# A change to a kernel

A Trainium2 kernel in raw Bass. Each change is traced through the code before it is run; then its result is given, and at the end why.

## The inputs

From the reference program:

~~~python
kernel_name = 'mk_perceiver_d1_seqx_r4_1ae3d5'
~~~

The reference program's inputs, by name, type and shape:

~~~text
x: float32 [2, 64, 256]
ctx_1024: float32 [2, 1024, 256]
L0_xattn_Wq: float32 [256, 1024]
L0_xattn_Wkv: float32 [256, 2048]
L0_xattn_null_key: float32 [64]
L0_xattn_null_value: float32 [64]
L0_xattn_Wout: float32 [1024, 256]
L0_xattn_bout: float32 [256]
L0_attn_Wq: float32 [256, 256]
L0_attn_Wk: float32 [256, 256]
L0_attn_Wv: float32 [256, 512]
L0_attn_Wg: float32 [256, 512]
L0_attn_Wgk1: float32 [256, 16]
L0_attn_Wgk2: float32 [16, 256]
L0_attn_bgk2: float32 [256]
L0_attn_Wo: float32 [512, 256]
L0_attn_g_norm_weight: float32 [128]
L0_ffn_wg: float32 [256, 8]
L0_ffn_fc1_w: float32 [8, 1024, 256]
L0_ffn_fc1_b: float32 [8, 1024]
L0_ffn_fc2_w: float32 [8, 1024, 256]
L0_ffn_fc2_b: float32 [8, 256]
L0_ffn_ln_gamma: float32 [256]
L0_ffn_ln_beta: float32 [256]
~~~

## The kernel

This version passes the check below. Parts that the changes do not touch are left out, as marked.

~~~python
from contextlib import ExitStack
import numpy as np
import concourse.bass as bass
from concourse import mybir
F32 = mybir.dt.float32
F32R = mybir.dt.float32r
BF16 = mybir.dt.bfloat16
F16 = mybir.dt.float16
U32 = mybir.dt.uint32
ALU = mybir.AluOpType
ACT = mybir.ActivationFunctionType
AX = mybir.AxisListType
P = 128
B, S, D = 2, 64, 256
NK = 1024
H, DH = 16, 64
INNER = H * DH
DC = D // P
CK = 256
NC = NK // CK
KT = CK // P
G = 2
HG = H // G
PG = HG // 2
NPAIR = H // 2
PK = PG // KT
LH, LDK, LDV, LR = 4, 64, 128, 16
UNIT = 1024.0
SCORE_SCALE = DH ** -0.5 / UNIT ** 2
LEVELS = [32, 16, 8, 4, 2, 1]
NL = len(LEVELS)
GATE_NORM = 16.0
E, FH = 8, 1024
FC = FH // P
N_TOK = B * S
CAP = 2 * int(1.25 * ((N_TOK + E - 1) // E))
SLOTS = 64
LN_EPS = 1e-5
GATE_EPS = 1.1920929e-07
assert B * S == P and CAP <= SLOTS
C_EYE, C_ONES, C_STRICT, C_IOTA8, C_FIRST, C_MASK, C_DECAY, C_SLOT = 0, 128, 256, 384, 392, 400, 784, 1552
C_WIDTH = C_SLOT + E * SLOTS
def shape_constants():
    c = np.zeros((P, C_WIDTH), np.float32)
    t = np.arange(P)
    c[:, C_EYE:C_EYE + P] = np.eye(P)
    c[:, C_STRICT:C_STRICT + P] = t[:, None] < t[None, :]
    c[:, C_ONES:C_ONES + P] = 1.0
    c[:, C_IOTA8:C_IOTA8 + E] = np.arange(E)
    c[:, C_FIRST:C_FIRST + E] = np.arange(E) * SLOTS + 1
    for n, half in enumerate(LEVELS):
        block, right = t // (2 * half), t // half % 2 == 1
        edge = block * 2 * half + half
        cols = t[right]
        same = block[:, None] == block[None, cols]
        c[:, C_MASK + n * 64:C_MASK + (n + 1) * 64] = same & ~right[:, None]
        u, at = t[:, None], t[None, :]
        in_right = (u >= edge[None, :]) & (u <= at)
        in_left = (u > at) & (u < edge[None, :])
        c[:, C_DECAY + n * P:C_DECAY + (n + 1) * P] = np.where(right[None, :], in_right, in_left)
    c[:, C_SLOT:] = np.arange(1, E * SLOTS + 1)
    return c
def block_kernel(nc, a, out):
    with ExitStack() as whole:
        def sem(name):
            return whole.enter_context(nc.semaphore(name))
        def alloc(stack, name, shape, dt=F32):
            return stack.enter_context(nc.sbuf_tensor(name, shape, dt))
        ps = whole.enter_context(nc.psum_tensor("ps", [P, 8, 512], F32))
        def keep(name, shape, dt=F32):
            return alloc(whole, name, shape, dt)
        const = keep("const", [P, C_WIDTH])
        eye = const[:, C_EYE:C_EYE + P]
        strict = const[:, C_STRICT:C_STRICT + P]
        ones = const[:, C_ONES:C_ONES + P]
        iota8 = const[:, C_IOTA8:C_IOTA8 + E]
        first_slot = const[:, C_FIRST:C_FIRST + E]
        slot_no = const[:, C_SLOT:C_SLOT + E * SLOTS]
        minus_half = keep("minus_half", [P, LH])
        warmer = keep("warmer", [P, 512], BF16)
        strict_b = keep("strict_b", [P, P], BF16)
        ones_b = keep("ones_b", [P, P], BF16)
        x0 = keep("x0", [P, D])
        x1 = keep("x1", [P, D])
        x2 = keep("x2", [P, D])
        xn = keep("xn", [P, D])
        xnT = keep("xnT", [P, DC, P])
# ... lines 88 to 91 left out
        stat = keep("stat", [P, 4, 16])
        w_lq = keep("w_lq", [P, DC, LH * LDK])
        w_lk = keep("w_lk", [P, DC, LH * LDK])
        w_lv = keep("w_lv", [P, DC, LH * LDV])
        w_lg = keep("w_lg", [P, DC, LH * LDV])
# ... lines 97 to 102 left out
        attn_a = ExitStack()
# ... lines 104 to 113 left out
        NE = 4
# ... lines 115 to 118 left out
        null_k = alloc(attn_a, "null_k", [P, P])
        null_kt = alloc(attn_a, "null_kt", [P, P])
        qT = alloc(attn_a, "qT", [P, NPAIR, P])
        alloc(attn_a, "rest_of_seven_experts", [P, 5888])
        attn_b = ExitStack()
        w_v = alloc(attn_b, "w_v", [P, DC, INNER])
        w_out = alloc(attn_b, "w_out", [P, FC, D])
# ... lines 126 to 138 left out
        lin = ExitStack()
        lqT = alloc(lin, "lqT", [P, 2, 2, P])
        lkT = alloc(lin, "lkT", [P, 2, P])
        lowT = alloc(lin, "lowT", [32, P])
        gate = alloc(lin, "gate", [P, 4, LH * LDK])
        lv = alloc(lin, "lv", [P, LH * LDV])
        silu = alloc(lin, "silu", [P, 2, LH * LDV])
        decay_p1 = alloc(lin, "decay_p1", [P, 4, P])
        decay_rest = alloc(lin, "decay_rest", [P, 2, NL - 4, P])
        kx = alloc(lin, "kx", [P, 2, NL, P])
        qx = alloc(lin, "qx", [P, 2, NL, 2, P])
        att = alloc(lin, "att", [P, LH, P])
        lo = qx[:].rearrange("p j n r t -> p (j n r t)").rearrange("p (k d) -> p k d", d=LH * LDV)
        loT = decay_p1
        lstat = alloc(lin, "lstat", [P, 4, LH])
        lin.close()
        moe = whole
        top = alloc(moe, "top", [P, E])
# ... lines 157 to 178 left out
        ld_x = sem("ld_x")
        ld_eye = sem("ld_eye")
        ld_const = sem("ld_const")
        null_sums = sem("null_sums")
        null_values = sem("null_values")
        half_ready = sem("half_ready")
        warmer_ready = sem("warmer_ready")
# ... lines 186 to 199 left out
        rstd_ready = sem("rstd_ready")
        xn_ready = sem("xn_ready")
        xnT_psum = sem("xnT_psum")
# ... lines 203 to 242 left out
        qk_ready = sem("qk_ready")
        v_psum = sem("v_psum")
        v_ready = sem("v_ready")
        g_psum = sem("g_psum")
        gln_ready = sem("gln_ready")
        g_ready = sem("g_ready")
        dec_psum = sem("dec_psum")
        dec_ready = sem("dec_ready")
        dec_copy = sem("dec_copy")
        lk_ready = sem("lk_ready")
        gtanh_ready = sem("gtanh_ready")
        kx_ready = sem("kx_ready")
        kx_pool = sem("kx_pool")
        gain_ready = sem("gain_ready")
        own_psum = sem("own_psum")
        qx_ready = sem("qx_ready")
        lev_psum = sem("lev_psum")
        att_ready = sem("att_ready")
        lo_psum = sem("lo_psum")
        sq_ready = sem("sq_ready")
        ms_ready = sem("ms_ready")
        lr_ready = sem("lr_ready")
        lo_ready = sem("lo_ready")
# ... lines 266 to 293 left out
        NU = len(units)
        STEPS = NU * KT
        AHEAD = KT + 1
        def mix_bank(half, g):
            return 2 * half + g
        K_BANK, S_BANK = 4, 6
        NULL_BANK = (3, 0)
        Y_BANK = (2, 5)
        def den_bank(g):
            return (4, 6)[g]
        def value_bank(g):
            return (5, 7)[g]
        def w_k_piece(w, i):
            return w[:, i // KT, :, (i % KT) * PK * P:(i % KT + 1) * PK * P]
        block = whole.enter_context(nc.Block())
        @block.sync
        def _(sp):
            def load_ctxT(n):
                if n >= 2:
                    if n == 2:
                        sp.wait_ge(first_ready, 1)
                    else:
                        sp.wait_ge(ctxT_ready, n - 2)
                cols = slice(n * CK, (n + 1) * CK)
                sp.dma_start(stage_t[:, n % 2], a["ctxT"][:, cols].rearrange("(c p) n -> p c n", p=P)).then_inc(ld_ctxT[n], 16)
            def load_ctx(n):
                if n >= 2:
                    sp.wait_ge(ctx_ready, n - 1)
                rows = slice(n * CK, (n + 1) * CK)
                sp.dma_start(stage_n[:, n % 2], a["ctx"][rows].rearrange("(t p) d -> p t d", p=P)).then_inc(ld_ctx[n], 16)
            def load_wk(i):
                sp.dma_start(w_k_piece(w_k_stage, i),
                             a["Wkv"][:, i * PK * P:(i + 1) * PK * P].rearrange("(c p) n -> p c n", p=P)).then_inc(ld_wk[i], 16)
            def chunked(name, p=P):
                return a[name].rearrange("(c p) n -> p c n", p=p)
            def in_each_row(name):
                return a[name].rearrange("(o d) -> o d", o=1).broadcast_to([P, a[name].shape[0]])
            sp.dma_start(x0[:], a["x"]).then_inc(ld_x, 16)
            sp.dma_start(const[:, 0:C_STRICT], a["const"][:, 0:C_STRICT]).then_inc(ld_eye, 16)
            load_wk(0)
            load_ctxT(0)
            for half in range(2):
                cols = slice(half * 512, (half + 1) * 512)
                sp.dma_start(w_q[:, :, cols], chunked("Wq")[:, :, cols]).then_inc(ld_wq[half], 16)
            load_wk(1)
            sp.dma_start(null_k[:], a["null_k"]).then_inc(ld_null, 16)
# ... lines 340 to 343 left out
            load_ctxT(1)
            load_ctx(1)
            sp.dma_start(const[:, C_STRICT:], a["const"][:, C_STRICT:]).then_inc(ld_const, 16)
            sp.dma_start(bout[:], in_each_row("bout")).then_inc(ld_small, 16)
            sp.dma_start(gamma[:], in_each_row("gamma")).then_inc(ld_small, 16)
            sp.dma_start(beta[:], in_each_row("beta")).then_inc(ld_small, 16)
            sp.dma_start(gnorm[:], in_each_row("gnorm")).then_inc(ld_small, 16)
            sp.dma_start(b1[:], a["b1"]).then_inc(ld_small, 16)
            def spread_queries(g):
                sp.wait_ge(q_low, g + 1)
                for r in range(2):
                    for half in range(2):
                        sp.dma_start(q_two[64 * half:64 * half + 64, g, r],
                                     q_split[64 * r:64 * r + 64, g]).then_inc(ld_q[g], 16)
            spread_queries(0)
            spread_queries(1)
            for e in range(E):
                half = SLOTS * (e % 2)
                sp.dma_start(b2[half:half + SLOTS, e // 2, :],
                             a["b2"][e:e + 1, :].broadcast_to([SLOTS, D])).then_inc(ld_small, 16)
            sp.dma_start(w_v[:], a["Wkv"][:, INNER:2 * INNER].rearrange("(c p) n -> p c n", p=P)).then_inc(ld_wv, 16)
            sp.dma_start(w_out[:], chunked("Wout")).then_inc(ld_wv, 16)
# ... lines 366 to 378 left out
            for e in range(E):
# ... lines 380 to 384 left out
                if e == 2:
                    sp.wait_ge(mix_done, STEPS)
                    sp.wait_ge(esum_ready, STEPS)
                if e == 7:
                    sp.wait_ge(wo_psum, 1)
                sp.dma_start(w1[e][:], a["fc1T"][e].rearrange("(c p) n -> p c n", p=P)).then_inc(ld_exp[e], 16)
                sp.dma_start(w2[e][:], a["fc2"][e].rearrange("(c p) n -> p c n", p=P)).then_inc(ld_exp[e], 16)
# ... lines 392 to 395 left out
        def _(pool):
            nc.gpsimd.memset(warmer[:], 0.5).then_inc(warmer_ready, 1)
            nc.gpsimd.memset(minus_half[:], -0.5).then_inc(half_ready, 1)
            pool.wait_ge(half_ready, 1)
            def low_part(dst, full, high):
                return nc.gpsimd.tensor_tensor(dst, full, high.bitcast(F32), ALU.subtract)
            def low_wk(i):
                pool.wait_ge(wk_high, i + 1)
                low_part(w_k_piece(w_k_l, i), w_k_piece(w_k_stage, i), w_k_piece(w_k_h, i)).then_inc(wk_ready[i], 1)
            def low_ctxT(n):
                pool.wait_ge(ctxT_high, n)
                low_part(ctxT_l[:, n % 2], stage_t[:, n % 2], ctxT_h[:, n % 2]).then_inc(ctxT_ready, 1)
            def low_ctx(n):
                pool.wait_ge(ctx_high, n + 1)
                low_part(ctx_l[:, n % 2], stage_n[:, n % 2], ctx_h[:, n % 2]).then_inc(ctx_ready, 1)
            for n in range(3):
                pool.wait_ge(var_ready, n + 1)
                nc.gpsimd.tensor_tensor(stat[:, n, 9:10], stat[:, n, 8:9], minus_half[:, 0:1], ALU.pow).then_inc(rstd_ready, 1)
                if n == 0:
# ... lines 415 to 421 left out
                    for r in range(2):
                        row = slice(64 * r, 64 * r + 1)
                        heads = ex_sum[row].rearrange("p (j r) b q -> p r j (b q)", r=2)[:, r]
                        nc.gpsimd.tensor_copy(heads, null_ex[row]).then_inc(null_sums, 1)
                    pool.wait_ge(null_sums, 2)
                    low_ctx(0)
                    for n in range(1, B * NC):
                        low_ctx(n)
                        if n + 1 < B * NC:
                            low_ctxT(n + 1)
                    pool.wait_ge(ld_null_v, 16)
                    nc.gpsimd.tensor_scalar(null_ex[:], null_ex[:], null_v[:], None, ALU.mult).then_inc(null_values, 1)
                    pool.wait_ge(ld_const, 16)
                    nc.gpsimd.tensor_copy(strict_b[:], strict).then_inc(triangle_ready, 1)
                    nc.gpsimd.tensor_copy(ones_b[:], ones).then_inc(triangle_ready, 1)
                    pool.wait_ge(wo_psum, 1)
                    nc.gpsimd.memset(lowT[:], 1.0).then_inc(zero_ready, 1)
                    nc.gpsimd.memset(lqT[:], 0.0).then_inc(zero_ready, 1)
                if n == 1:
                    pool.wait_ge(lk_ready, 1)
                    for pair, first, last in ((1, 0, 4), (0, 4, NL), (1, 4, NL)):
                        pool.wait_ge(dec_copy, 1 if first == 0 else 2)
                        dec = decay_p1[:] if first == 0 else decay_rest[:, pair]
                        nc.gpsimd.tensor_tensor(kx[:, pair, first:last], dec,
                                                lkT[:, pair].unsqueeze(1).broadcast_to([P, last - first, P]),
                                                ALU.mult).then_inc(kx_pool, 1)
                    pool.wait_ge(ms_ready, 1)
                    nc.gpsimd.tensor_tensor(lstat[:, 2], lstat[:, 1], minus_half[:], ALU.pow).then_inc(lr_ready, 1)
                if n == 2:
                    nc.gpsimd.memset(hT[:], 0.0).then_inc(zero_ready, 1)
            pool.wait_ge(var_ready, 4)
            nc.gpsimd.tensor_tensor(stat[:, 3, 9:10], stat[:, 3, 8:9], minus_half[:, 0:1], ALU.pow).then_inc(rstd_ready, 1)
        @block.scalar
        def _(act):
            seq = [0]
            def link(ins):
                seq[0] += 1
                ins.then_inc(act_seq, 1)
                act.wait_ge(act_seq, seq[0])
            def copy(dst, src, done):
                nc.scalar.activation(dst, src, ACT.Copy).then_inc(done, 1)
            def split_wk(i):
                act.wait_ge(ld_wk[i], 16)
                copy(w_k_piece(w_k_h, i), w_k_piece(w_k_stage, i), wk_high)
# ... lines 466 to 516 left out
            link(nc.scalar.activation(gate[:, 1], gate[:, 0], ACT.Exp, scale=-1.0))
            nc.scalar.activation(gate[:, 2], gate[:, 1], ACT.Ln, bias=1.0).then_inc(gln_ready, 1)
            act.wait_ge(qk_psum, 1)
            copy(lkT[:], ps[:, 5, 0:2 * P].rearrange("p (j t) -> p j t", j=2), lk_ready)
            def decay_exp(dst, bank, done):
                nc.scalar.activation(dst, ps[:, bank], ACT.Exp, scale=1.0 / GATE_NORM).then_inc(done, 1)
            act.wait_ge(dec_psum, 1)
            decay_exp(ps[:, 6], 6, dec_ready)
            act.wait_ge(dec_psum, 2)
            decay_exp(decay_p1[:].rearrange("p l t -> p (l t)"), 7, dec_copy)
            decay_exp(ps[:, 7], 7, dec_ready)
            act.wait_ge(dec_psum, 3)
            decay_exp(decay_rest[:].rearrange("p j l t -> p (j l t)"), 2, dec_copy)
            decay_exp(ps[:, 2], 2, dec_ready)
            act.preload_act_table_set("exp_and_others")
            act.wait_ge(v_psum, 1)
            copy(lv[:], ps[:, 4], v_ready)
            act.wait_ge(g_psum, 1)
            nc.scalar.activation(silu[:, 0], ps[:, 5], ACT.Tanh, scale=0.5).then_inc(gtanh_ready, 1)
            for h in range(LH):
                act.wait_ge(lo_psum, h // 2 + 1)
                nc.scalar.activation(lo[:, 0, h * LDV:(h + 1) * LDV],
                                     ps[:, 2 + h // 2, (h % 2) * LDV:(h % 2 + 1) * LDV], ACT.Square,
                                     accum_out=lstat[:, 0, h:h + 1]).then_inc(sq_ready, 1)
            for half in range(2):
                act.wait_ge(loT_psum, half + 1)
                copy(loT[:, 2 * half:2 * half + 2], ps[:, 6 + half, 0:2 * P].rearrange("p (c t) -> p c t", t=P), loT_ready)
            act.wait_ge(xnT_psum, 3)
            copy(xnT[:], ps[:, 0, 0:DC * P].rearrange("p (c t) -> p c t", c=DC), xnT_ready)
            act.wait_ge(below_ready, 1)
# ... lines 547 to 568 left out
        def _(dve):
            V = nc.vector
            seq = [0]
            def link(ins):
                seq[0] += 1
                ins.then_inc(dve_seq, 1)
                dve.wait_ge(dve_seq, seq[0])
            def norm_stats(n, src):
                link(V.bn_stats(stat[:, n, 0:6], src))
                link(V.bn_aggr(stat[:, n, 6:8], stat[:, n, 0:6]))
                V.tensor_scalar(stat[:, n, 8:9], stat[:, n, 7:8], LN_EPS, None, ALU.add).then_inc(var_ready, 1)
            def normalise(n, dst, src):
                dve.wait_ge(rstd_ready, n + 1)
                return V.tensor_scalar(dst, src, stat[:, n, 6:7], stat[:, n, 9:10], ALU.subtract, ALU.mult)
            def low_part(dst, full, high):
                return V.tensor_tensor(dst, full, high.bitcast(F32), ALU.subtract)
            def split_wk(i):
                dve.wait_ge(wk_high, i + 1)
                low_part(w_k_piece(w_k_l, i), w_k_piece(w_k_stage, i), w_k_piece(w_k_h, i)).then_inc(wk_ready[i], 1)
            def high_ctxT(n):
                dve.wait_ge(ld_ctxT[n], 16)
                if n >= 2:
                    dve.wait_ge(k_psum, G * KT * (n - 1))
                V.tensor_copy(ctxT_h[:, n % 2], stage_t[:, n % 2]).then_inc(ctxT_high, 1)
            def high_ctx(n):
                dve.wait_ge(ld_ctx[n], 16)
                if n >= 2:
                    dve.wait_ge(mix_done, G * KT * (n - 1))
                V.tensor_copy(ctx_h[:, n % 2], stage_n[:, n % 2]).then_inc(ctx_high, 1)
            def split_queries(g):
                dve.wait_ge(q_tanh, g + 1)
                full = qT[:, PG * g:PG * (g + 1)]
                V.tensor_scalar(q_split[:, g, 0], full, UNIT, None, ALU.mult).then_inc(q_high, 1)
                dve.wait_ge(q_high, g + 1)
                V.scalar_tensor_tensor(out=q_split[:, g, 1], in0=full, scalar=UNIT, in1=q_split[:, g, 0], op0=ALU.mult,
                                       op1=ALU.subtract).then_inc(q_low, 1)
            def low_keys(kp):
                u, i = divmod(kp, KT)
                for r in range(2):
                    mine, other = slice(64 * r, 64 * r + 64), slice(64 - 64 * r, 128 - 64 * r)
                    dve.wait_ge(k_high, 2 * kp + r + 1)
                    V.scalar_tensor_tensor(out=keys[other, u % 2, PK * i:PK * (i + 1), r],
                                           in0=ps[mine, K_BANK + kp % 2].rearrange("p (j n) -> p j n", j=PK), scalar=UNIT,
                                           in1=keys[mine, u % 2, PK * i:PK * (i + 1), r], op0=ALU.mult,
                                           op1=ALU.subtract).then_inc(k_ready, 1)
            def evacuate(u):
                b, c, g = units[u]
                dve.wait_ge(mix_done, KT * (u + 1))
                for half in range(DC):
                    V.tensor_copy(mixT[:, half, HG * g:HG * (g + 1), b, :],
                                  ps[:, mix_bank(half, g)].rearrange("p (h q) -> p h q", q=S)).then_inc(mixT_ready, 1)
            def add_to_sum(s):
                b, c, g = units[s // KT]
                total = ex_sum[:, HG * g:HG * (g + 1), b, :]
                if s == 0:
                    dve.wait_ge(null_sums, 2)
                else:
                    dve.wait_ge(esum_ready, s)
                V.tensor_tensor(total, total, ps[:, S_BANK + s % 2].rearrange("p (h q) -> p h q", q=S),
                                ALU.add).then_inc(esum_ready, 1)
# ... lines 629 to 672 left out
            for g in range(G):
# ... lines 674 to 677 left out
                dve.wait_ge(share_ready, g + 1)
                V.tensor_tensor(mine, mine, share[:, g], ALU.mult).then_inc(o_ready, 1)
            dve.wait_ge(wo_psum, 1)
            norm_stats(1, ps[:, 2, 0:D])
            normalise(1, xn[:], ps[:, 2, 0:D]).then_inc(xn_ready, 1)
            V.tensor_copy(x1[:], ps[:, 2, 0:D]).then_inc(x1_ready, 1)
            dve.wait_ge(low_psum, 1)
            dve.wait_ge(zero_ready, 3)
            V.tensor_copy(lowT[0:LR], ps[0:LR, 3, 0:P]).then_inc(low_ready, 1)
            queries = ps[:, 1, 0:2 * P].rearrange("p (j t) -> p j t", j=2)
            def scaled_queries(r):
                rows = slice(64 * r, 64 * r + 64)
                V.tensor_scalar(lqT[rows, :, r, :], queries[rows], LDK ** -0.5, None, ALU.mult).then_inc(qk_ready, 1)
            dve.wait_ge(gln_ready, 1)
            V.scalar_tensor_tensor(out=gate[:, 3], in0=ps[:, 3, D:2 * D], scalar=0.0, in1=gate[:, 2], op0=ALU.min,
                                   op1=ALU.subtract).then_inc(g_ready, 1)
            dve.wait_ge(qk_psum, 1)
            scaled_queries(0)
            scaled_queries(1)
            dve.wait_ge(qk_ready, 2)
            dve.wait_ge(lk_ready, 1)
            def decayed_queries(pair, first, dec):
                count = dec.shape[1]
                V.tensor_tensor(qx[:, pair, first:first + count], dec.unsqueeze(2).broadcast_to([P, count, 2, P]),
                                lqT[:, pair].unsqueeze(1).broadcast_to([P, count, 2, P]), ALU.mult).then_inc(qx_ready, 1)
            def in_bank(bank):
                return ps[:, bank].rearrange("p (l t) -> p l t", t=P)
            dve.wait_ge(dec_ready, 1)
            V.tensor_tensor(kx[:, 0, 0:4], in_bank(6), lkT[:, 0].unsqueeze(1).broadcast_to([P, 4, P]),
                            ALU.mult).then_inc(kx_ready, 1)
            decayed_queries(0, 0, in_bank(6))
            dve.wait_ge(dec_ready, 2)
            decayed_queries(1, 0, in_bank(7))
            dve.wait_ge(dec_ready, 3)
            decayed_queries(0, 4, in_bank(2)[:, 0:2])
            decayed_queries(1, 4, in_bank(2)[:, 2:4])
            dve.wait_ge(own_psum, 1)
            V.tensor_tensor(att[:], ps[:, 0].rearrange("p (h t) -> p h t", t=P), eye.unsqueeze(1).broadcast_to([P, LH, P]),
                            ALU.mult).then_inc(att_ready, 1)
            for n, half in enumerate(LEVELS):
                dve.wait_ge(lev_psum, 1 + n // 2)
                at = 256 * (n % 2)
                src = ps[:, (1, 6, 7)[n // 2], at:at + 256].rearrange("p (h m l) -> p h m l", h=LH, l=half)
                mask = const[:, C_MASK + 64 * n:C_MASK + 64 * n + 64].bitcast(U32).rearrange("p (m l) -> p m l", l=half)
                mask = mask.unsqueeze(1).broadcast_to([P, LH, 64 // half, half])
                dst = att[:].rearrange("p h (m w l) -> p h m w l", w=2, l=half)[:, :, :, 1, :]
                dve.wait_ge(att_ready, n + 1)
                V.copy_predicated(dst, mask, src).then_inc(att_ready, 1)
            dve.wait_ge(gtanh_ready, 1)
            link(V.scalar_tensor_tensor(out=silu[:, 1], in0=silu[:, 0], scalar=1.0, in1=ps[:, 5], op0=ALU.add,
                                        op1=ALU.mult))
            V.tensor_tensor(lo[:, 1].rearrange("p (h d) -> p h d", d=LDV),
                            silu[:, 1].rearrange("p (h d) -> p h d", d=LDV),
                            gnorm[:].unsqueeze(1).broadcast_to([P, LH, LDV]), ALU.mult).then_inc(gain_ready, 1)
            dve.wait_ge(sq_ready, 4)
            V.tensor_scalar(lstat[:, 1], lstat[:, 0], 4.0 / LDV, 4.0 * LN_EPS, ALU.mult, ALU.add).then_inc(ms_ready, 1)
            dve.wait_ge(lr_ready, 1)
            dve.wait_ge(gain_ready, 1)
            for h in range(LH):
                V.scalar_tensor_tensor(out=lo[:, 2, h * LDV:(h + 1) * LDV],
                                       in0=ps[:, 2 + h // 2, (h % 2) * LDV:(h % 2 + 1) * LDV],
                                       scalar=lstat[:, 2, h:h + 1], in1=lo[:, 1, h * LDV:(h + 1) * LDV],
                                       op0=ALU.mult, op1=ALU.mult).then_inc(lo_ready, 1)
            dve.wait_ge(lw_psum, 1)
            norm_stats(2, ps[:, 4, 0:D])
            normalise(2, xn[:], ps[:, 4, 0:D]).then_inc(xn_ready, 1)
            V.tensor_tensor(x2[:], ps[:, 4, 0:D], beta[:], ALU.add).then_inc(x2_ready, 1)
            dve.wait_ge(xn_ready, 3)
            link(V.tensor_copy(xn_h[:], xn[:]))
            low_part(xn_l[:], xn[:], xn_h[:]).then_inc(xn_split, 1)
            dve.wait_ge(rl_psum, 1)
            logits = ps[:, 1, 0:E]
            link(V.max(top[:], logits))
            link(V.max_index(top_idx[:], top[:], logits))
            V.tensor_tensor(pick[:], iota8.unsqueeze(1).broadcast_to([P, 2, E]),
                            top_idx[:, 0:2].unsqueeze(2).broadcast_to([P, 2, E]), ALU.is_equal).then_inc(pick_ready, 1)
            V.tensor_scalar(below[:], top[:], top[:, 0:1], None, ALU.subtract).then_inc(below_ready, 1)
            dve.wait_ge(loc_psum, 1)
            places = ps[:, 2, 0:2 * E].rearrange("p (k e) -> p k e", k=2)
# ... lines 757 to 764 left out
            def one_hot(cols):
                link(V.tensor_scalar(onehot[:, cols], slot_no[:, cols], slot[:, 0:1], None, ALU.is_equal))
                V.scalar_tensor_tensor(out=onehot[:, cols], in0=slot_no[:, cols], scalar=slot[:, 1:2],
                                       in1=onehot[:, cols].bitcast(F32), op0=ALU.is_equal, op1=ALU.add).then_inc(oh_ready, 1)
# ... lines 769 to 778 left out
            def gated_one_hot():
                for k in range(2):
                    ins = V.tensor_scalar(gated[:, k], slot_no, slot[:, k:k + 1], gates[:, k:k + 1], ALU.is_equal,
                                          ALU.mult)
                link(ins)
                V.tensor_tensor(gated[:, 0], gated[:, 0], gated[:, 1], ALU.add).then_inc(gated_ready, 1)
# ... lines 785 to 802 left out
            def rows_out(n):
                dve.wait_ge(y_psum, n + 1)
                if n >= 2:
                    dve.wait_ge(c_psum, n - 1)
                V.scalar_tensor_tensor(out=ysb[:, n % 2], in0=ps[:, Y_BANK[n % 2], 0:D], scalar=0.5, in1=b2[:, n],
                                       op0=ALU.mult, op1=ALU.add).then_inc(y_ready, 1)
# ... lines 809 to 826 left out
        def _(pe):
            MM = nc.tensor.matmul
            def warm(n, bank):
                for _ in range(n):
                    MM(ps[:, bank], warmer[:, 0:P], warmer[:], start=True, stop=True)
            def transpose_xn(n):
                pe.wait_ge(xn_ready, n + 1)
                for c in range(DC):
                    last = nc.tensor.transpose(ps[:, 0, c * P:(c + 1) * P], xn[:, c * P:(c + 1) * P], eye)
                last.then_inc(xnT_psum, 1)
            def split_product(dst, lhs, rhs, start, stop):
                parts = [(0, 0), (0, 1), (1, 0)]
                for m, (i, j) in enumerate(parts):
                    last = MM(dst, lhs[i], rhs[j], start=start and m == 0, stop=stop and m == len(parts) - 1)
                return last
# ... lines 842 to 889 left out
            def denominators(g):
                pe.wait_ge(esum_ready, STEPS - (G - 1 - g) * KT)
                for j in range(PG):
                    for r in range(2):
                        h = HG * g + 2 * j + r
                        last = MM(ps[64 * r:64 * r + 64, den_bank(g), j * P:(j + 1) * P], ones[:, 0:DH],
                                  ex_sum[:, h].rearrange("p b q -> p (b q)"), start=True, stop=True)
                last.then_inc(den_psum, 1)
# ... lines 898 to 910 left out
            def output(g):
                if g == 0:
                    pe.wait_ge(x0_ready, 1)
                    pe.wait_ge(mixT_last, DC)
                    MM(ps[:, 2, 0:D], eye, x0[:], start=True, stop=False)
                pe.wait_ge(o_ready, g + 1)
                for n in range(4 * g, 4 * g + 4):
                    last = MM(ps[:, 2, 0:D], mixedT[:, n], w_out[:, n], start=False, stop=n == FC - 1)
                if g == G - 1:
                    last.then_inc(wo_psum, 1)
# ... lines 921 to 942 left out
            LAG = 2
# ... lines 944 to 960 left out
            output(0)
            output(1)
            warm(10, 7)
            transpose_xn(1)
            warm(2, 7)
            pe.wait_ge(xnT_ready, 2)
            pe.wait_ge(ld_lin, 16 * 8)
# ... lines 968 to 971 left out
            def query_or_key(w, weight, j):
                for c in range(DC):
                    last = MM(ps[:, (1, 5)[w], j * P:(j + 1) * P], weight[:, c, j * P:(j + 1) * P],
                              xnT[:, c], start=c == 0, stop=c == DC - 1)
                return last
            query_or_key(0, w_lq, 0)
            pe.wait_ge(low_ready, 1)
            MM(ps[:, 3, D:2 * D], lowT[0:LR + 1], w_gk2[0:LR + 1], start=True, stop=True).then_inc(logit_psum, 1)
            query_or_key(0, w_lq, 1)
            query_or_key(1, w_lk, 0)
            query_or_key(1, w_lk, 1).then_inc(qk_psum, 1)
            pe.wait_ge(g_ready, 1)
            for pair in range(2):
                MM(ps[:, 6 + pair], gate[:, 3, pair * P:(pair + 1) * P], const[:, C_DECAY:C_DECAY + 4 * P], start=True,
                   stop=True).then_inc(dec_psum, 1)
            for pair in range(2):
                last = MM(ps[:, 2, 2 * pair * P:2 * (pair + 1) * P], gate[:, 3, pair * P:(pair + 1) * P],
                          const[:, C_DECAY + 4 * P:C_DECAY + NL * P], start=True, stop=True)
            last.then_inc(dec_psum, 1)
            pe.wait_ge(qk_ready, 2)
            pe.wait_ge(lk_ready, 1)
            for pair in range(2):
                last = MM(ps[:, 0, 2 * pair * P:2 * (pair + 1) * P], lkT[:, pair], lqT[:, pair], start=True, stop=True)
            last.then_inc(own_psum, 1)
            def level(pair, n):
                half, at = LEVELS[n], 256 * (n % 2) + 128 * pair
                right = qx[:, pair, n].rearrange("p r (m w l) -> p r m w l", w=2, l=half)[:, :, :, 1, :]
                return MM(ps[:, (1, 6, 7)[n // 2], at:at + 128], kx[:, pair, n], right, start=True, stop=True)
            pe.wait_ge(kx_ready, 1)
            pe.wait_ge(qx_ready, 1)
            for n in range(4):
                level(0, n)
            MM(ps[:, 4], xnT[:, 0], w_lv[:, 0], start=True, stop=False)
            MM(ps[:, 4], xnT[:, 1], w_lv[:, 1], start=False, stop=True).then_inc(v_psum, 1)
            pe.wait_ge(kx_pool, 1)
            pe.wait_ge(qx_ready, 2)
            for n in range(4):
                last = level(1, n)
                if n % 2:
                    last.then_inc(lev_psum, 1)
            MM(ps[:, 5], xnT[:, 0], w_lg[:, 0], start=True, stop=False)
            for pair in range(2):
                pe.wait_ge(kx_pool, 2 + pair)
                pe.wait_ge(qx_ready, 3 + pair)
                for n in range(4, NL):
                    last = level(pair, n)
            last.then_inc(lev_psum, 1)
            MM(ps[:, 5], xnT[:, 1], w_lg[:, 1], start=False, stop=True).then_inc(g_psum, 1)
            pe.wait_ge(v_ready, 1)
            for h in range(LH):
                pe.wait_ge(att_ready, NL + 1)
                last = MM(ps[:, 2 + h // 2, (h % 2) * LDV:(h % 2 + 1) * LDV], att[:, h], lv[:, h * LDV:(h + 1) * LDV],
                          start=True, stop=True)
                if h % 2:
                    last.then_inc(lo_psum, 1)
            pe.wait_ge(x1_ready, 1)
            MM(ps[:, 4, 0:D], eye, x1[:], start=True, stop=False)
            warm(6, 0)
            for h in range(LH):
                pe.wait_ge(lo_ready, h + 1)
                last = nc.tensor.transpose(ps[:, 6 + h // 2, (h % 2) * P:(h % 2 + 1) * P], lo[:, 2, h * P:(h + 1) * P], eye)
                if h % 2:
                    last.then_inc(loT_psum, 1)
            for h in range(LH):
# ... lines 1036 to 1054 left out
            def dispatch(dst, c, cols):
                MM(dst, xn_h[:, c * P:(c + 1) * P], onehot[:, cols], start=True, stop=False)
                return MM(dst, xn_l[:, c * P:(c + 1) * P], onehot[:, cols], start=False, stop=True)
# ... lines 1058 to 1064 left out
            def up(n):
                for j in range(2):
                    pe.wait_ge(ld_exp[2 * n + j], 32)
                for half in range(2):
                    if n:
                        pe.wait_ge(hid_ready, 2 * (n - 1) + half + 1)
                    for c in range(DC):
                        for j in range(2):
                            e = 2 * n + j
                            last = MM(ps[SLOTS * j:SLOTS * (j + 1), half], xd[:, c, e * SLOTS:(e + 1) * SLOTS],
                                      w1[e][:, c, half * 512:(half + 1) * 512], start=c == 0, stop=c == DC - 1)
                    last.then_inc(f1_psum, 1)
            def turn(n):
                for half in range(2):
                    pe.wait_ge(hid_ready, 2 * n + half + 1)
                    if n:
                        pe.wait_ge(hu_ready, 2 * (n - 1) + half + 1)
                    for c in range(4):
                        last = nc.tensor.transpose(ps[:, 6 + half, c * P:(c + 1) * P],
                                                   hid[:, (4 * half + c) * P:(4 * half + c + 1) * P], eye)
                    last.then_inc(hidT_psum, 1)
            def down(n):
                pe.wait_ge(hT_ready, 2 * n + 2)
                if n >= 2:
                    pe.wait_ge(y_ready, n - 1)
                for c in range(FC):
                    for j in range(2):
                        last = MM(ps[SLOTS * j:SLOTS * (j + 1), Y_BANK[n % 2], 0:D], hT[:, n % 2, c, j], w2[2 * n + j][:, c],
                                  start=c == 0, stop=c == FC - 1)
                last.then_inc(y_psum, 1)
            def combine(n):
                pe.wait_ge(y_ready, n + 1)
                if n == 0:
                    pe.wait_ge(gatedT_ready, 1)
                MM(ps[:, 4, 0:D], gatedT[:, n], ysb[:, n % 2], start=False, stop=n == E // 2 - 1).then_inc(c_psum, 1)
# ... lines 1100 to 1123 left out
_PLAIN = {
# ... lines 1125 to 1129 left out
def kernel(**inputs):
# ... lines 1131 to 1133 left out
    arrays = {short: v[name] for short, name in _PLAIN.items()}
# ... lines 1135 to 1141 left out
    for r in range(2):
        null_k[DH * r:DH * (r + 1), DH * r:DH * (r + 1)] = v["L0_xattn_null_key"][:, None]
    arrays["null_k"], arrays["null_v"] = null_k, np.tile(v["L0_xattn_null_value"], 2)[:, None]
    arrays["const"] = shape_constants()
    nc = _bacc.Bacc("TRN2", target_bir_lowering=False, num_devices=1)
    feed, a = {}, {}
    for name, x in arrays.items():
        feed[f"in_{name}"] = x = np.ascontiguousarray(x)
        a[name] = nc.dram_tensor(f"in_{name}", x.shape, mybir.dt.from_np(x.dtype), kind="ExternalInput").ap()
    out = nc.dram_tensor("out_x", (P, D), F32, kind="ExternalOutput").ap()
# ... lines 1152 to 1155 left out
~~~

## The check

Each version is built for the chip and then run in the instruction-level simulator with its race detector on. The run must end, and the outputs must be finite and agree with the reference within bounds. A version can fail by a data race, a semaphore race, a deadlock, NaN or inf, wrong values, a read of memory that it has not written, or a refusal by the build. The simulator fills memory that was never written with NaN and refuses most reads of bytes that still belong to an earlier tile.

## Change 1, to the kernel above

~~~diff
--- before.py
+++ after.py
@@ -38,10 +38,12 @@
 LN_EPS = 1e-5
 GATE_EPS = 1.1920929e-07
 assert B * S == P and CAP <= SLOTS
-C_EYE, C_ONES, C_STRICT, C_IOTA8, C_FIRST, C_MASK, C_DECAY, C_SLOT = 0, 128, 256, 384, 392, 400, 784, 1552
-C_WIDTH = C_SLOT + E * SLOTS
+C_EYE, C_ONES, C_STRICT, C_IOTA8, C_FIRST, C_MASK, C_SLOT = 0, 128, 256, 384, 392, 400, 784
+C_HEAD = C_SLOT + E * SLOTS
+C_WIDTH = C_HEAD + 2
 def shape_constants():
     c = np.zeros((P, C_WIDTH), np.float32)
+    reach = np.zeros((P, NL * P), np.float32)
     t = np.arange(P)
     c[:, C_EYE:C_EYE + P] = np.eye(P)
     c[:, C_STRICT:C_STRICT + P] = t[:, None] < t[None, :]
@@ -57,9 +59,11 @@
         u, at = t[:, None], t[None, :]
         in_right = (u >= edge[None, :]) & (u <= at)
         in_left = (u > at) & (u < edge[None, :])
-        c[:, C_DECAY + n * P:C_DECAY + (n + 1) * P] = np.where(right[None, :], in_right, in_left)
-    c[:, C_SLOT:] = np.arange(1, E * SLOTS + 1)
-    return c
+        reach[:, n * P:(n + 1) * P] = np.where(right[None, :], in_right, in_left)
+    c[:, C_SLOT:C_HEAD] = np.arange(1, E * SLOTS + 1)
+    for r in range(2):
+        c[64 * r:64 * r + 64, C_HEAD + r] = 1.0
+    return c, reach
 def block_kernel(nc, a, out):
     with ExitStack() as whole:
         def sem(name):
@@ -76,10 +80,12 @@
         iota8 = const[:, C_IOTA8:C_IOTA8 + E]
         first_slot = const[:, C_FIRST:C_FIRST + E]
         slot_no = const[:, C_SLOT:C_SLOT + E * SLOTS]
+        head_ones = const[:, C_HEAD:C_HEAD + 2]
         minus_half = keep("minus_half", [P, LH])
         warmer = keep("warmer", [P, 512], BF16)
         strict_b = keep("strict_b", [P, P], BF16)
         ones_b = keep("ones_b", [P, P], BF16)
+        decay_mask = keep("decay_mask", [P, NL * P], F32R)
         x0 = keep("x0", [P, D])
         x1 = keep("x1", [P, D])
         x2 = keep("x2", [P, D])
@@ -119,7 +125,8 @@
         null_k = alloc(attn_a, "null_k", [P, P])
         null_kt = alloc(attn_a, "null_kt", [P, P])
         qT = alloc(attn_a, "qT", [P, NPAIR, P])
-        alloc(attn_a, "rest_of_seven_experts", [P, 5888])
+        mask_stage = alloc(attn_a, "mask_stage", [P, NL * P])
+        alloc(attn_a, "rest_of_seven_experts", [P, 5120])
         attn_b = ExitStack()
         w_v = alloc(attn_b, "w_v", [P, DC, INNER])
         w_out = alloc(attn_b, "w_out", [P, FC, D])
@@ -141,8 +148,12 @@
         lkT = alloc(lin, "lkT", [P, 2, P])
         lowT = alloc(lin, "lowT", [32, P])
         gate = alloc(lin, "gate", [P, 4, LH * LDK])
+        gate_h = alloc(lin, "gate_h", [P, LH * LDK], F32R)
+        gate_l = alloc(lin, "gate_l", [P, LH * LDK], F32R)
+        own_scale = alloc(lin, "own_scale", [P, LH])
         lv = alloc(lin, "lv", [P, LH * LDV])
         silu = alloc(lin, "silu", [P, 2, LH * LDV])
+        own = silu[:, 1, 0:2 * P].rearrange("p (j t) -> p j t", j=2)
         decay_p1 = alloc(lin, "decay_p1", [P, 4, P])
         decay_rest = alloc(lin, "decay_rest", [P, 2, NL - 4, P])
         kx = alloc(lin, "kx", [P, 2, NL, P])
@@ -150,6 +161,8 @@
         att = alloc(lin, "att", [P, LH, P])
         lo = qx[:].rearrange("p j n r t -> p (j n r t)").rearrange("p (k d) -> p k d", d=LH * LDV)
         loT = decay_p1
+        turn_o = kx[:, 0, 0:LH]
+        turn_x = att[:, 0]
         lstat = alloc(lin, "lstat", [P, 4, LH])
         lin.close()
         moe = whole
@@ -179,6 +192,7 @@
         ld_x = sem("ld_x")
         ld_eye = sem("ld_eye")
         ld_const = sem("ld_const")
+        ld_reach = sem("ld_reach")
         null_sums = sem("null_sums")
         null_values = sem("null_values")
         half_ready = sem("half_ready")
@@ -255,6 +269,15 @@
         kx_pool = sem("kx_pool")
         gain_ready = sem("gain_ready")
         own_psum = sem("own_psum")
+        own_ready = sem("own_ready")
+        own_scaled = sem("own_scaled")
+        own_written = sem("own_written")
+        coarse_ready = sem("coarse_ready")
+        g_high = sem("g_high")
+        g_low = sem("g_low")
+        mask_ready = sem("mask_ready")
+        turn_ready = sem("turn_ready")
+        lo_turn = sem("lo_turn")
         qx_ready = sem("qx_ready")
         lev_psum = sem("lev_psum")
         att_ready = sem("att_ready")
@@ -344,6 +367,7 @@
             load_ctxT(1)
             load_ctx(1)
             sp.dma_start(const[:, C_STRICT:], a["const"][:, C_STRICT:]).then_inc(ld_const, 16)
+            sp.dma_start(mask_stage[:], a["reach"]).then_inc(ld_reach, 16)
             sp.dma_start(bout[:], in_each_row("bout")).then_inc(ld_small, 16)
             sp.dma_start(gamma[:], in_each_row("gamma")).then_inc(ld_small, 16)
             sp.dma_start(beta[:], in_each_row("beta")).then_inc(ld_small, 16)
@@ -385,6 +409,7 @@
                 if e == 2:
                     sp.wait_ge(mix_done, STEPS)
                     sp.wait_ge(esum_ready, STEPS)
+                    sp.wait_ge(mask_ready, 1)
                 if e == 7:
                     sp.wait_ge(wo_psum, 1)
                 sp.dma_start(w1[e][:], a["fc1T"][e].rearrange("(c p) n -> p c n", p=P)).then_inc(ld_exp[e], 16)
@@ -434,11 +459,18 @@
                     pool.wait_ge(ld_const, 16)
                     nc.gpsimd.tensor_copy(strict_b[:], strict).then_inc(triangle_ready, 1)
                     nc.gpsimd.tensor_copy(ones_b[:], ones).then_inc(triangle_ready, 1)
+                    pool.wait_ge(ld_reach, 16)
+                    nc.gpsimd.tensor_copy(decay_mask[:], mask_stage[:]).then_inc(mask_ready, 1)
                     pool.wait_ge(wo_psum, 1)
                     nc.gpsimd.memset(lowT[:], 1.0).then_inc(zero_ready, 1)
                     nc.gpsimd.memset(lqT[:], 0.0).then_inc(zero_ready, 1)
                 if n == 1:
                     pool.wait_ge(lk_ready, 1)
+                    for r in range(2):
+                        rows = slice(64 * r, 64 * r + 64)
+                        pool.wait_ge(qk_ready, r + 1)
+                        nc.gpsimd.tensor_tensor(own[rows], lqT[rows, :, r, :], lkT[rows], ALU.mult).then_inc(own_ready, 1)
+                        pool.wait_ge(own_ready, r + 1)
                     for pair, first, last in ((1, 0, 4), (0, 4, NL), (1, 4, NL)):
                         pool.wait_ge(dec_copy, 1 if first == 0 else 2)
                         dec = decay_p1[:] if first == 0 else decay_rest[:, pair]
@@ -528,9 +560,21 @@
             act.wait_ge(dec_psum, 3)
             decay_exp(decay_rest[:].rearrange("p j l t -> p (j l t)"), 2, dec_copy)
             decay_exp(ps[:, 2], 2, dec_ready)
+            act.wait_ge(own_psum, 1)
+            copy(own_scale[:], ps[:, 0, 0:LH], own_scaled)
+            act.wait_ge(own_scaled, 1)
+            for h in range(LH):
+                nc.scalar.activation(att[:, h], eye, ACT.Copy, scale=own_scale[:, h:h + 1]).then_inc(own_written, 1)
             act.preload_act_table_set("exp_and_others")
             act.wait_ge(v_psum, 1)
             copy(lv[:], ps[:, 4], v_ready)
+            act.wait_ge(lev_psum, 1)
+            act.wait_ge(own_written, LH)
+            half = LEVELS[0]
+            for left in range(0, P, 2 * half):
+                rows, right = slice(left, left + half), slice(left + half, left + 2 * half)
+                src = ps[rows, 1, 0:256].rearrange("p (h t) -> p h t", h=LH)
+                copy(att[rows, :, right], src[:, :, left // 2:left // 2 + half], coarse_ready)
             act.wait_ge(g_psum, 1)
             nc.scalar.activation(silu[:, 0], ps[:, 5], ACT.Tanh, scale=0.5).then_inc(gtanh_ready, 1)
             for h in range(LH):
@@ -679,7 +723,9 @@
                 V.tensor_tensor(mine, mine, share[:, g], ALU.mult).then_inc(o_ready, 1)
             dve.wait_ge(wo_psum, 1)
             norm_stats(1, ps[:, 2, 0:D])
-            normalise(1, xn[:], ps[:, 2, 0:D]).then_inc(xn_ready, 1)
+            V.tensor_scalar(xn[:], ps[:, 2, 0:D], stat[:, 1, 6:7], None, ALU.subtract).then_inc(xn_ready, 1)
+            dve.wait_ge(rstd_ready, 2)
+            V.tensor_scalar(turn_x, eye, stat[:, 1, 9:10], None, ALU.mult).then_inc(turn_ready, 1)
             V.tensor_copy(x1[:], ps[:, 2, 0:D]).then_inc(x1_ready, 1)
             dve.wait_ge(low_psum, 1)
             dve.wait_ge(zero_ready, 3)
@@ -689,8 +735,12 @@
                 rows = slice(64 * r, 64 * r + 64)
                 V.tensor_scalar(lqT[rows, :, r, :], queries[rows], LDK ** -0.5, None, ALU.mult).then_inc(qk_ready, 1)
             dve.wait_ge(gln_ready, 1)
-            V.scalar_tensor_tensor(out=gate[:, 3], in0=ps[:, 3, D:2 * D], scalar=0.0, in1=gate[:, 2], op0=ALU.min,
-                                   op1=ALU.subtract).then_inc(g_ready, 1)
+            for dst, done in ((gate_h, g_high), (gate[:, 3], g_ready)):
+                V.scalar_tensor_tensor(out=dst[:], in0=ps[:, 3, D:2 * D], scalar=0.0, in1=gate[:, 2], op0=ALU.min,
+                                       op1=ALU.subtract).then_inc(done, 1)
+            dve.wait_ge(g_high, 1)
+            dve.wait_ge(g_ready, 1)
+            low_part(gate_l[:], gate[:, 3], gate_h[:]).then_inc(g_low, 1)
             dve.wait_ge(qk_psum, 1)
             scaled_queries(0)
             scaled_queries(1)
@@ -711,17 +761,17 @@
             dve.wait_ge(dec_ready, 3)
             decayed_queries(0, 4, in_bank(2)[:, 0:2])
             decayed_queries(1, 4, in_bank(2)[:, 2:4])
-            dve.wait_ge(own_psum, 1)
-            V.tensor_tensor(att[:], ps[:, 0].rearrange("p (h t) -> p h t", t=P), eye.unsqueeze(1).broadcast_to([P, LH, P]),
-                            ALU.mult).then_inc(att_ready, 1)
-            for n, half in enumerate(LEVELS):
+            dve.wait_ge(coarse_ready, P // (2 * LEVELS[0]))
+            for n in range(1, NL):
+                half = LEVELS[n]
                 dve.wait_ge(lev_psum, 1 + n // 2)
                 at = 256 * (n % 2)
                 src = ps[:, (1, 6, 7)[n // 2], at:at + 256].rearrange("p (h m l) -> p h m l", h=LH, l=half)
                 mask = const[:, C_MASK + 64 * n:C_MASK + 64 * n + 64].bitcast(U32).rearrange("p (m l) -> p m l", l=half)
                 mask = mask.unsqueeze(1).broadcast_to([P, LH, 64 // half, half])
                 dst = att[:].rearrange("p h (m w l) -> p h m w l", w=2, l=half)[:, :, :, 1, :]
-                dve.wait_ge(att_ready, n + 1)
+                if n > 1:
+                    dve.wait_ge(att_ready, n - 1)
                 V.copy_predicated(dst, mask, src).then_inc(att_ready, 1)
             dve.wait_ge(gtanh_ready, 1)
             link(V.scalar_tensor_tensor(out=silu[:, 1], in0=silu[:, 0], scalar=1.0, in1=ps[:, 5], op0=ALU.add,
@@ -729,15 +779,16 @@
             V.tensor_tensor(lo[:, 1].rearrange("p (h d) -> p h d", d=LDV),
                             silu[:, 1].rearrange("p (h d) -> p h d", d=LDV),
                             gnorm[:].unsqueeze(1).broadcast_to([P, LH, LDV]), ALU.mult).then_inc(gain_ready, 1)
-            dve.wait_ge(sq_ready, 4)
+            dve.wait_ge(gain_ready, 1)
+            for half in range(2):
+                cols = slice(2 * half * LDV, 2 * (half + 1) * LDV)
+                dve.wait_ge(lo_psum, half + 1)
+                dve.wait_ge(sq_ready, 2 * (half + 1))
+                V.tensor_tensor(lo[:, 2, cols], ps[:, 2 + half, 0:2 * LDV], lo[:, 1, cols], ALU.mult).then_inc(lo_ready, 1)
             V.tensor_scalar(lstat[:, 1], lstat[:, 0], 4.0 / LDV, 4.0 * LN_EPS, ALU.mult, ALU.add).then_inc(ms_ready, 1)
             dve.wait_ge(lr_ready, 1)
-            dve.wait_ge(gain_ready, 1)
             for h in range(LH):
-                V.scalar_tensor_tensor(out=lo[:, 2, h * LDV:(h + 1) * LDV],
-                                       in0=ps[:, 2 + h // 2, (h % 2) * LDV:(h % 2 + 1) * LDV],
-                                       scalar=lstat[:, 2, h:h + 1], in1=lo[:, 1, h * LDV:(h + 1) * LDV],
-                                       op0=ALU.mult, op1=ALU.mult).then_inc(lo_ready, 1)
+                V.tensor_scalar(turn_o[:, h], eye, lstat[:, 2, h:h + 1], None, ALU.mult).then_inc(lo_turn, 1)
             dve.wait_ge(lw_psum, 1)
             norm_stats(2, ps[:, 4, 0:D])
             normalise(2, xn[:], ps[:, 4, 0:D]).then_inc(xn_ready, 1)
@@ -961,7 +1012,11 @@
             output(0)
             output(1)
             warm(10, 7)
-            transpose_xn(1)
+            pe.wait_ge(xn_ready, 2)
+            pe.wait_ge(turn_ready, 1)
+            for c in range(DC):
+                last = MM(ps[:, 0, c * P:(c + 1) * P], xn[:, c * P:(c + 1) * P], turn_x, start=True, stop=True)
+            last.then_inc(xnT_psum, 1)
             warm(2, 7)
             pe.wait_ge(xnT_ready, 2)
             pe.wait_ge(ld_lin, 16 * 8)
@@ -980,18 +1035,26 @@
             query_or_key(0, w_lq, 1)
             query_or_key(1, w_lk, 0)
             query_or_key(1, w_lk, 1).then_inc(qk_psum, 1)
-            pe.wait_ge(g_ready, 1)
+            def decay_part(part, pair, dst, cols, start, stop):
+                return MM(dst, part[:, pair * P:(pair + 1) * P], decay_mask[:, cols], start=start, stop=stop,
+                          skip_group_check=True)
+            near, far = slice(0, 4 * P), slice(4 * P, NL * P)
+            pe.wait_ge(mask_ready, 1)
+            pe.wait_ge(g_high, 1)
             for pair in range(2):
-                MM(ps[:, 6 + pair], gate[:, 3, pair * P:(pair + 1) * P], const[:, C_DECAY:C_DECAY + 4 * P], start=True,
-                   stop=True).then_inc(dec_psum, 1)
+                decay_part(gate_h, pair, ps[:, 6 + pair], near, True, False)
+            pe.wait_ge(g_low, 1)
             for pair in range(2):
-                last = MM(ps[:, 2, 2 * pair * P:2 * (pair + 1) * P], gate[:, 3, pair * P:(pair + 1) * P],
-                          const[:, C_DECAY + 4 * P:C_DECAY + NL * P], start=True, stop=True)
+                decay_part(gate_l, pair, ps[:, 6 + pair], near, False, True).then_inc(dec_psum, 1)
+            for part in (gate_h, gate_l):
+                for pair in range(2):
+                    last = decay_part(part, pair, ps[:, 2, 2 * pair * P:2 * (pair + 1) * P], far,
+                                      part is gate_h and pair == 0, part is gate_l)
             last.then_inc(dec_psum, 1)
-            pe.wait_ge(qk_ready, 2)
-            pe.wait_ge(lk_ready, 1)
+            MM(ps[:, 4], xnT[:, 0], w_lv[:, 0], start=True, stop=False)
+            pe.wait_ge(own_ready, 2)
             for pair in range(2):
-                last = MM(ps[:, 0, 2 * pair * P:2 * (pair + 1) * P], lkT[:, pair], lqT[:, pair], start=True, stop=True)
+                last = MM(ps[:, 0, 2 * pair:2 * pair + 2], own[:, pair], head_ones, start=True, stop=True)
             last.then_inc(own_psum, 1)
             def level(pair, n):
                 half, at = LEVELS[n], 256 * (n % 2) + 128 * pair
@@ -1001,7 +1064,6 @@
             pe.wait_ge(qx_ready, 1)
             for n in range(4):
                 level(0, n)
-            MM(ps[:, 4], xnT[:, 0], w_lv[:, 0], start=True, stop=False)
             MM(ps[:, 4], xnT[:, 1], w_lv[:, 1], start=False, stop=True).then_inc(v_psum, 1)
             pe.wait_ge(kx_pool, 1)
             pe.wait_ge(qx_ready, 2)
@@ -1009,17 +1071,18 @@
                 last = level(1, n)
                 if n % 2:
                     last.then_inc(lev_psum, 1)
-            MM(ps[:, 5], xnT[:, 0], w_lg[:, 0], start=True, stop=False)
             for pair in range(2):
                 pe.wait_ge(kx_pool, 2 + pair)
                 pe.wait_ge(qx_ready, 3 + pair)
                 for n in range(4, NL):
                     last = level(pair, n)
             last.then_inc(lev_psum, 1)
-            MM(ps[:, 5], xnT[:, 1], w_lg[:, 1], start=False, stop=True).then_inc(g_psum, 1)
+            for c in range(DC):
+                last = MM(ps[:, 5], xnT[:, c], w_lg[:, c], start=c == 0, stop=c == DC - 1)
+            last.then_inc(g_psum, 1)
             pe.wait_ge(v_ready, 1)
             for h in range(LH):
-                pe.wait_ge(att_ready, NL + 1)
+                pe.wait_ge(att_ready, NL - 1)
                 last = MM(ps[:, 2 + h // 2, (h % 2) * LDV:(h % 2 + 1) * LDV], att[:, h], lv[:, h * LDV:(h + 1) * LDV],
                           start=True, stop=True)
                 if h % 2:
@@ -1028,8 +1091,10 @@
             MM(ps[:, 4, 0:D], eye, x1[:], start=True, stop=False)
             warm(6, 0)
             for h in range(LH):
-                pe.wait_ge(lo_ready, h + 1)
-                last = nc.tensor.transpose(ps[:, 6 + h // 2, (h % 2) * P:(h % 2 + 1) * P], lo[:, 2, h * P:(h + 1) * P], eye)
+                pe.wait_ge(lo_ready, h // 2 + 1)
+                pe.wait_ge(lo_turn, h + 1)
+                last = MM(ps[:, 6 + h // 2, (h % 2) * P:(h % 2 + 1) * P], lo[:, 2, h * P:(h + 1) * P], turn_o[:, h],
+                          start=True, stop=True)
                 if h % 2:
                     last.then_inc(loT_psum, 1)
             for h in range(LH):
@@ -1142,7 +1207,7 @@
     for r in range(2):
         null_k[DH * r:DH * (r + 1), DH * r:DH * (r + 1)] = v["L0_xattn_null_key"][:, None]
     arrays["null_k"], arrays["null_v"] = null_k, np.tile(v["L0_xattn_null_value"], 2)[:, None]
-    arrays["const"] = shape_constants()
+    arrays["const"], arrays["reach"] = shape_constants()
     nc = _bacc.Bacc("TRN2", target_bir_lowering=False, num_devices=1)
     feed, a = {}, {}
     for name, x in arrays.items():
~~~

### Trace

1. Hunks in order.
   - Constants: `C_DECAY` leaves `const`, `C_HEAD` (2 columns) joins, and `reach` becomes its own [128,768] array.
   - Buffers: `decay_mask` (F32R), `mask_stage` carved from the expert filler, `gate_h`, `gate_l`, `own_scale`. Views: `own` in `silu[:,1]`, `turn_o` in `kx[:,0]`, `turn_x` in `att[:,0]`.
   - Ten semaphores.
   - SP: load of `reach`, and a wait on `mask_ready` before expert 2.
   - Pool: copy to `decay_mask`, two products into `own`.
   - ACT: `own_scale`, diagonal `att`, two coarse copies from bank 1.
   - DVE: centred `xn` and `turn_x`, the gate split, levels 1 to 5 only, unscaled `lo[:,2]`, `turn_o`.
   - PE: products with diagonals replace transposes, split decay products, `own` product in bank 0, moved bank 4 and 5 products.
   - Host: two arrays returned.

2. Layout. `C_SLOT` = 784 = 400 + 6·64, so masks end where slots begin. `C_HEAD` = 1296 and the width is 1298. `const` shrinks by 766 columns (3064 bytes) and `decay_mask` adds 3072, a net 8 bytes. The filler is 768 + 5120 = 5888, unchanged. `lin` grows by 1024 + 1024 + 16 bytes; the total cannot be formed from the printed lines.

3. Can an expert load land on `mask_stage`? From the end of a 28672-float region it spans floats 22784 to 23552, inside the sixth expert if they are laid in order at 4096 floats each. The SP waits `mask_ready` at e == 2. Pool's copy waits `ld_reach`, whose DMA is earlier in SP's stream, and the copy comes before Pool's `wo_psum` wait. No cycle appears.

4. Layer norm. DVE writes xn = x − mean, waits `rstd_ready` 2, and writes `turn_x` = eye·rstd. PE waits `xn_ready` 2 and `turn_ready` 1. `MM(out, xn[:, c], turn_x)` gives out[d,t] = xn[t,d]·rstd[t], the old transpose. Is `att[:,0]` free so early? DVE has passed `wo_psum`, the same point at which Pool starts writing `lin` buffers. The next writer is ACT, after `own_psum`, which follows this product in PE's program order, and the Trainium skill says MATMULs complete in that order. Bank 2 is still read by the `x1` copy, while PE is on banks 0 and 7.

5. Gate split. `gate_h` and `gate[:,3]` both come from min(bank 3, 0) − `gate[:,2]`, after `gln_ready`. `low_part` waits both `g_high` and `g_ready`. Its operands are the F32 row and `gate_h` bitcast to F32; its destination is F32R, so each decay product has F32R on both sides. Zeros and ones survive rounding in `decay_mask`, and PE waits `mask_ready`.

6. Decay accumulation. Banks 6 and 7 take high with start, then low without start. Bank 2: high pair 0 at columns 0–255 with start True, high pair 1 at 256–511 with False, then low for both with False. Does pair 1 add to stale data? By the Trainium skill's PSUM page a start clears the bits over the whole 2 KiB bank for the written quadrants; M = 128 covers all four. Pair 1 overwrites, both lows add. A second start would have lost pair 0; the condition `part is gate_h and pair == 0` prevents it. `dec_psum` reaches 1, 2, 3 as ACT expects. DVE's reads of bank 2 precede `g_low` in its queue.

7. Own scores. Pool waits `lk_ready` and `qk_ready` r+1, and multiplies `lqT[rows,:,r,:]` by `lkT[rows]`, both [64,2,128] on the same partitions. For r = 0 rows 0–63, for r = 1 rows 64–127: every byte of `own` is written by `own_ready` 2. The operands are in SBUF, legal for Pool. PE contracts `own[:,pair]` (128×128) with `head_ones` (128×2) into bank 0 columns 0–1, then 2–3, so column h = 2·pair + r. `head_ones` was loaded before Pool passed `ld_const`, which lies behind `own_ready`. The second start clears bits only; column 0's data stay.

8. Were dropped waits replaced? PE no longer waits `qk_ready` 2 and `lk_ready`, but `own_ready` 2 follows both in Pool. So bank 1 is released by the query copies and bank 5 by the key copy before reuse. `own` is overwritten by DVE's `silu[:,1]` only after `gtanh_ready`, behind `g_psum`, itself behind the `own` product on PE.

9. ACT diagonal. It copies four columns, waits `own_scaled`, and writes eye·scale for four heads. The operand is a [P,1] SBUF scale, which the Trainium skill allows on ACTIVATE. Off-diagonal entries become finite zeros. `own_written` reaches 4 and is waited on before the coarse copies.

10. Coarse level. LEVELS[0] = 32: left = 0 takes rows 0–31, targets columns 32–63, sources 0–31; left = 64 takes rows 64–95, targets 96–127, sources 32–63. Bank 1 columns 0–255 hold four heads of 64 right columns, and the old mask selected exactly these rows. `lev_psum` 1 comes after level(1,1), so both pairs are present. Could DVE read bank 1 alongside ACT? It first waits `coarse_ready` 128 // 64 = 2, matching two copies. Nothing else writes bank 1 in that span.

11. Finer levels. n = 1 has no `att_ready` wait, n = 2 waits 1, n = 5 waits 4, and the final value is 5 = NL − 1, as PE expects. Bank waits 1, 2, 2, 3, 3 match three `lev_psum` increments. The bank 4 product's early start stays open across PE's writes to banks 0, 1 and 6 only. Bank 5's two products are now adjacent, after `lev_psum` 3.

12. Progress. ACT waits `own_psum`, `v_psum`, `lev_psum` in that order. PE emits the first after `own_ready`, the second after `qx_ready` 1, the third after `kx_pool` 1 and `qx_ready` 2. Those need `dec_ready` and `dec_copy`, which ACT emits before its `own_psum` wait. Pool's `own` products need DVE's `qk_ready`, which precedes every DVE wait on ACT's new work. The graph is acyclic.

13. Output norm. For half 0 DVE waits `lo_psum` 1 and `sq_ready` 2, so ACT has left bank 2; for half 1 the values are 2 and 4, for bank 3. One PSUM input and one SBUF input is legal. `lo_ready` reaches 2 and PE asks 1, 1, 2, 2. `sq_ready` 4 also covers `lstat[:,0]`. `turn_o[:,h]` is eye·rstd, `lo_turn` runs 1 to 4, and the product scales token t correctly. The old `kx[:,0]` readers on PE finished before `lo_psum`.

14. Omitted project_keys, scores and similar helpers are not touched by the hunks. The riskiest new access is DVE's read and merge around ACT's coarse copies of bank 1 and `att`; `dve.wait_ge(coarse_ready, P // (2 * LEVELS[0]))` closes it. The bank 2 accumulation is closed by its single start. No fault remains on the printed lines, with the `lin` growth and the unseen allocations as residual doubt. The forecast is a pass.

Verdict before the run: it passes the check (chance of passing: 87 in 100).

### Result

The version passed the check.

## Why change 1 passed

A near version failed with a data race:

~~~text
RaceCondition: Single-core race (core 0)
WRITE(att) without proper synchronization with prior op WRITE(att) which is Activation instruction #191, but this WRITE is only synchronized with Activation instructions through #189.
Prior Instruction I-602 : ACT Activation wait:S[own_written]>=4 out=[dt.float32@att_set+32:[[512, 32], [128, 4], [1, 32]]] in=[dt.float32@ps_set+512:[[4096, 32], [64, 4], [1, 32]], 0, 1, 0] func=ActivationFunctionType.Copy  update:S[coarse_ready]++1
[cut]
~~~

From that version to this one:

~~~diff
--- before.py
+++ after.py
@@ -571,10 +571,9 @@
             act.wait_ge(lev_psum, 1)
             act.wait_ge(own_written, LH)
-            for n in range(2):
-                half = LEVELS[n]
-                for left in range(0, P, 2 * half):
-                    rows, right = slice(left, left + half), slice(left + half, left + 2 * half)
-                    src = ps[rows, 1, 256 * n:256 * n + 256].rearrange("p (h t) -> p h t", h=LH)
-                    copy(att[rows, :, right], src[:, :, left // 2:left // 2 + half], coarse_ready)
+            half = LEVELS[0]
+            for left in range(0, P, 2 * half):
+                rows, right = slice(left, left + half), slice(left + half, left + 2 * half)
+                src = ps[rows, 1, 0:256].rearrange("p (h t) -> p h t", h=LH)
+                copy(att[rows, :, right], src[:, :, left // 2:left // 2 + half], coarse_ready)
             act.wait_ge(g_psum, 1)
             nc.scalar.activation(silu[:, 0], ps[:, 5], ACT.Tanh, scale=0.5).then_inc(gtanh_ready, 1)
@@ -763,6 +762,6 @@
             decayed_queries(0, 4, in_bank(2)[:, 0:2])
             decayed_queries(1, 4, in_bank(2)[:, 2:4])
-            dve.wait_ge(own_written, LH)
-            for n in range(2, NL):
+            dve.wait_ge(coarse_ready, P // (2 * LEVELS[0]))
+            for n in range(1, NL):
                 half = LEVELS[n]
                 dve.wait_ge(lev_psum, 1 + n // 2)
@@ -772,6 +771,6 @@
                 mask = mask.unsqueeze(1).broadcast_to([P, LH, 64 // half, half])
                 dst = att[:].rearrange("p h (m w l) -> p h m w l", w=2, l=half)[:, :, :, 1, :]
-                if n > 2:
-                    dve.wait_ge(att_ready, n - 2)
+                if n > 1:
+                    dve.wait_ge(att_ready, n - 1)
                 V.copy_predicated(dst, mask, src).then_inc(att_ready, 1)
             dve.wait_ge(gtanh_ready, 1)
@@ -1083,7 +1082,6 @@
             last.then_inc(g_psum, 1)
             pe.wait_ge(v_ready, 1)
-            pe.wait_ge(coarse_ready, 6)
             for h in range(LH):
-                pe.wait_ge(att_ready, NL - 2)
+                pe.wait_ge(att_ready, NL - 1)
                 last = MM(ps[:, 2 + h // 2, (h % 2) * LDV:(h % 2 + 1) * LDV], att[:, h], lv[:, h * LDV:(h + 1) * LDV],
                           start=True, stop=True)
~~~

It could most easily have broken where `att` passes from the Activation engine to the Vector engine. ACT writes four diagonals, then two coarse copies; `V.copy_predicated` then writes strided columns of the same tile over all 128 rows. `dve.wait_ge(coarse_ready, P // (2 * LEVELS[0]))` is a wait for 2, and exactly two copies increment that semaphore, at `left` 0 and 64. The same wait keeps DVE's level 1 read of bank 1 behind ACT's reads of that bank.

The near version had six copies, for levels 0 and 1, and DVE waited only `own_written` for LH = 4. The message names I-602, a copy into `att` at offset 32 over 32 partitions: level 0, `left` 0. It carries the wait `own_written`>=4 and increments `coarse_ready`, so it runs after the latest ACT event that DVE had waited for. The DVE writer is not named; likely it is the first `copy_predicated`, level 2, whose column span includes 40 to 47.

The rule comes from the message: a write needs synchronization with the earlier write, judged here on access patterns. The masks select other rows, so whether a chip would lose data is not run.

The trace in hindsight. The forecast was right. Step 10 decided it: two copies, a wait for 128 // 64 = 2, and bank 1 not shared while ACT reads. Step 11's chain recounts: `att_ready` waits of 1 to 4 for n = 2 to 5, five increments, bank waits 1, 2, 2, 3, 3. Step 2's 3064 and 3072 bytes and step 3's 22784 to 23552 also recount.

The pass settles the doubt about the `lin` growth that step 2 could not total and step 14 kept open, and, in the simulator, the bank 2 accumulation of step 6. Step 3's expert order rests on left-out lines and is marked with an "if".

To carry over. When part of a tile's writes moves to another engine, check that what the next writer waits for covers the last of those writes, directly or through other engines, and not only an earlier step of that engine, even where masks keep the written elements apart.
